# A change to a kernel

A Trainium2 kernel in raw Bass. Each change is traced through the code before it is run; then its result is given, and at the end why.

## The inputs

From the reference program:

~~~python
kernel_name = 'mk_seq_preln_d2_jaxref_r8_33eab3'
~~~

The reference program's inputs, by name, type and shape:

~~~text
L0_attn_X: float32 [4, 512, 256]
L0_attn_ln_g: float32 [256]
L0_attn_ln_b: float32 [256]
L0_attn_Wq: float32 [256, 256]
L0_attn_bq: float32 [256]
L0_attn_Wk: float32 [256, 256]
L0_attn_bk: float32 [256]
L0_attn_Wv: float32 [256, 256]
L0_attn_bv: float32 [256]
L0_attn_Wo: float32 [256, 256]
L0_attn_bo: float32 [256]
L0_ffn_gate_W_packed: int32 [2048, 128]
L0_ffn_gate_scales: float32 [2048, 8]
L0_ffn_up_W_packed: int32 [2048, 128]
L0_ffn_up_scales: float32 [2048, 8]
L0_ffn_down_W_packed: int32 [256, 1024]
L0_ffn_down_scales: float32 [256, 64]
L1_attn_Wq: float32 [256, 256]
L1_attn_bq: float32 [256]
L1_attn_Wk: float32 [256, 256]
L1_attn_bk: float32 [256]
L1_attn_Wv: float32 [256, 256]
L1_attn_bv: float32 [256]
L1_attn_Wo: float32 [256, 256]
L1_attn_bo: float32 [256]
L1_ffn_gate_w: float32 [64, 256]
L1_ffn_w_gate_up: float32 [64, 352, 256]
L1_ffn_w_down: float32 [64, 256, 176]
L1_ffn_ws_gate_up: float32 [704, 256]
L1_ffn_ws_down: float32 [256, 352]
~~~

## The kernel

This version passes the check below. Parts that the changes do not touch are left out, as marked.

~~~python
from contextlib import ExitStack
import numpy as np
import concourse.bass as bass
from concourse import mybir
F32 = mybir.dt.float32
F32R = mybir.dt.float32r
BF16 = mybir.dt.bfloat16
I32 = mybir.dt.int32
U32 = mybir.dt.uint32
ALU = mybir.AluOpType
ACT = mybir.ActivationFunctionType
AX_X = mybir.AxisListType.X
P = 128
D = 256
T = 2048
S = 512
B = T // S
CT = 4
CHUNK = CT * P
NCH = T // CHUNK
KD = D // P
# ... lines 22 to 27 left out
    def sbuf(self, name, shape, dt=F32):
        return self.ctx.enter_context(self.nc.sbuf_tensor(f"{self.tag}_{name}", shape, dt))
    def psum(self, name, shape, dt=F32):
        return self.ctx.enter_context(self.nc.psum_tensor(f"{self.tag}_{name}", shape, dt))
    def sem(self, name):
        return self.ctx.enter_context(self.nc.semaphore(f"{self.tag}_{name}"))
# ... lines 34 to 55 left out
def wait(eng, sem, n):
    if not isinstance(n, int) or n > 0:
        eng.wait_ge(sem, n)
# ... lines 59 to 63 left out
class NormStats:
# ... lines 65 to 77 left out
    def on_vector(self, dve, tile, turn=0):
# ... lines 79 to 88 left out
        dve.tensor_tensor(self.tmp[:, :], self.root[:, :], self.root[:, :], ALU.mult)
        dve.drain()
        dve.tensor_tensor(self.inv[:, :], self.tmp[:, :], self.var[:, :], ALU.mult)
        dve.drain()
        dve.tensor_scalar(self.tmp[:, :], self.inv[:, :], -0.5, 1.5, ALU.mult, ALU.add)
        dve.drain()
        dve.tensor_tensor(self.rstd[:, :], self.tmp[:, :], self.root[:, :], ALU.mult)
        dve.drain()
    def on_scalar(self, act, turn=0):
        act.wait_ge(self.inv_done, turn + 1)
        act.activation(self.root[:, :], self.inv[:, :], ACT.Sqrt).then_inc(self.root_done, 1)
def token_tile(x, n):
    return x[:, bass.ds(n, 1), :].rearrange("p o d -> p (o d)")
def project_qkv(nc, tag, x_sb, ident, w, affine, q_dram, k_dram, v_dram, heads, pitch):
    hd = D // heads
    with ExitStack() as ctx:
        s = Scope(nc, ctx, tag)
        ns = NormStats(s)
# ... lines 107 to 114 left out
        xt = s.sbuf("xt", [P, KD, CHUNK])
        hi = s.sbuf("hi", [P, 2, KD, CHUNK], F32R)
        lo = s.sbuf("lo", [P, 2, KD, CHUNK], F32R)
        vs = s.sbuf("vs", [P, CT, heads * pitch])
        v4 = vs[:, :, :].rearrange("p i (h c) -> p i h c", c=pitch)
        ps_t = s.psum("ps_t", [P, KD, CHUNK])
        ps_qk = s.psum("ps_qk", [P, 2 * KD, CHUNK])
# ... lines 122 to 128 left out
        xt_ready = s.sem("xt_ready")
# ... lines 130 to 139 left out
        def _(sp):
# ... lines 141 to 149 left out
            def body(c, more):
                for j, dst in enumerate((q_dram, k_dram)):
                    sp.wait_ge(lo_done, c * NQ + (j + 1) * KD)
                    for part, t in enumerate((hi, lo)):
                        sp.dma_start(dst[part].rearrange("(k p) t -> p k t", p=P)[:, :, bass.ds(c * CHUNK, CHUNK)],
# ... lines 155 to 168 left out
        def _(dve):
            def norm(c):
                ns.on_vector(dve, lambda i: token_tile(x_sb, c * CT + i), c)
                if affine:
                    for i in range(CT):
                        dve.tensor_scalar(xo[:, i, :], token_tile(x_sb, c * CT + i), ns.mean(i), ns.rstd[:, i:i + 1],
                                          ALU.subtract, ALU.mult)
                    dve.drain()
                    ns2.on_vector(dve, lambda i: xo[:, i, :], c)
                    wait(dve, affine_loaded, 32 if isinstance(c, int) and c == 0 else 0)
                    for i in range(CT):
                        dve.scalar_tensor_tensor(out=x1[:, i, :], in0=xo[:, i, :], scalar=ns2.mean(i), in1=gb[:, 0, :],
                                                 op0=ALU.subtract, op1=ALU.mult)
                    dve.drain()
                wait(dve, transposed, c)
                for i in range(CT):
                    if affine:
                        ins = dve.scalar_tensor_tensor(out=xn[:, i, :], in0=x1[:, i, :], scalar=ns2.rstd[:, i:i + 1],
                                                       in1=gb[:, 1, :], op0=ALU.mult, op1=ALU.add)
                    else:
                        ins = dve.tensor_scalar(xn[:, i, :], token_tile(x_sb, c * CT + i), ns.mean(i),
                                                ns.rstd[:, i:i + 1], ALU.subtract, ALU.mult)
                    ins.then_inc(normed, 1)
            def body(c, more):
                if more:
                    norm(c + 1)
                wait(dve, qk_stored, c * 64)
                for n in range(NQ):
                    j, m = n // KD, n % KD
                    dve.wait_ge(hi_done, c * NQ + n + 1)
                    dve.scalar_tensor_tensor(out=lo[:, j, m, :], in0=ps_qk[:, n, :], scalar=bqk[:, j, m:m + 1],
                                             in1=hi[:, j, m, :], op0=ALU.add, op1=ALU.subtract).then_inc(lo_done, 1)
                wait(dve, v_stored, c * 16)
                for b in range(2):
                    dve.wait_ge(v_done, c * 2 + b + 1)
                    dve.tensor_tensor(v4[:, 2 * b:2 * b + 2, :, 0:hd],
                                      ps_v[:, b, :, :].rearrange("p i (h c) -> p i h c", c=hd),
                                      bv[:, :].rearrange("p (h c) -> p h c", c=hd).unsqueeze(1)
                                      .to_broadcast([P, 2, heads, hd]), ALU.add).then_inc(v_written, 1)
# ... lines 208 to 213 left out
        def _(act):
            def roots(c):
                ns.on_scalar(act, c)
                if affine:
                    ns2.on_scalar(act, c)
            def copy_xt(c):
                act.wait_ge(transposed, c + 1)
                wait(act, v_done, c * 2)
                act.activation(xt[:, :, :], ps_t[:, :, :], ACT.Copy).then_inc(xt_ready, 1)
            def body(c, more):
                if more:
                    roots(c + 1)
                wait(act, qk_stored, c * 64)
# ... lines 227 to 231 left out
                if more:
# ... lines 233 to 238 left out
        def _(pe):
            def turn(c):
                pe.wait_ge(normed, (c + 1) * CT)
                wait(pe, xt_ready, c)
                for k in range(KD):
                    for i in range(CT):
                        ins = pe.transpose(ps_t[:, k, i * P:(i + 1) * P], xn[:, i, k * P:(k + 1) * P], ident[:, :])
                ins.then_inc(transposed, 1)
            def body(c, more):
                pe.wait_ge(xt_ready, c + 1)
                for n in range(NQ):
                    j, m = n // KD, n % KD
                    wait(pe, lo_done, (c - 1) * NQ + n + 1)
                    for k in range(KD):
                        ins = pe.matmul(ps_qk[:, n, :], wt[j][:, k, m * P:(m + 1) * P], xt[:, k, :],
                                        start=k == 0, stop=k == KD - 1)
                    ins.then_inc(qk_done, 1)
                for b in range(2):
                    wait(pe, v_written, (c - 1) * 2 + b + 1)
                    for i in range(2):
                        for k in range(KD):
                            ins = pe.matmul(ps_v[:, b, i, :], xt[:, k, (2 * b + i) * P:(2 * b + i + 1) * P],
                                            wt[2][:, k, :], start=k == 0, stop=k == KD - 1)
                    ins.then_inc(v_done, 1)
                if more:
# ... lines 264 to 273 left out
class Unit:
# ... lines 275 to 281 left out
    def exists(self):
        return not isinstance(self.n, int) or 0 <= self.n < UNITS
def attention(nc, tag, ident, ident_bf, mask_q, q_dram, k_dram, v_dram, att_dram,
# ... lines 285 to 291 left out
    n_loads = sum(len(q) + len(k) for q, k in parts)
    with ExitStack() as ctx:
# ... lines 294 to 344 left out
        ng = sum(len(g) for g in groups)
        def group(step, n):
            return sum(len(g) for g in groups[:step]) + n
# ... lines 348 to 350 left out
        def _(sp):
            def load(u):
                z = u.slot
                b, g = u.n // 4, u.n % 4
                for a, both in enumerate(parts):
                    for dram, stack, blocks in ((q_dram, qs, both[0]), (k_dram, ks, both[1])):
# ... lines 357 to 422 left out
        def _(pe):
            def scores_q(u, step, part):
# ... lines 425 to 428 left out
                if step == 0 and part == 0 and not u.plus(-SLOTS).exists():
                    for sem in stack_set[z]:
                        pe.wait_ge(sem, 1)
                if step == 0 and part == 0:
                    pe.wait_ge(qk_loaded[z], (u.turn + 1) * 16 * n_loads)
                of_step = len(groups[step])
                for n in range((part * of_step + 1) // 2, ((part + 1) * of_step + 1) // 2):
                    g = group(step, n)
                    wait(pe, max_done, u.n * ng + g - 1)
                    bank = (u.c * ng + g) % 2
                    for a_h, h in enumerate(groups[step][n]):
# ... lines 440 to 449 left out
            def scores_k(u, j, part):
# ... lines 451 to 453 left out
                if j == 0 and part == 0:
                    pe.wait_ge(neg_loaded[z], (u.turn + 1) * 32)
                for n in [n for n in range(nx) if 2 * n // hu == j][part:part + 1]:
                    wait(pe, exp_done, u.n * nx + n - 1)
# ... lines 458 to 464 left out
            def values(u, j):
# ... lines 466 to 468 left out
                if j == 0:
                    pe.wait_ge(v_loaded[z], (u.turn + 1) * 16)
                    wait(pe, o_copied, u.n)
# ... lines 472 to 476 left out
            def turn_output(u):
# ... lines 478 to 480 left out
                wait(pe, normalized, u.n)
# ... lines 482 to 488 left out
            def turn_maxima(u):
# ... lines 490 to 492 left out
                wait(pe, normalized, u.n - 2)
# ... lines 494 to 510 left out
        def _(act):
            def exps(u, j, parts=(0, 1)):
                if not u.exists():
                    return
                for n in [n for n in range(nx) if 2 * n // hu == j][parts[0]:parts[-1] + 1]:
                    act.wait_ge(s2_done, u.n * nx + n + 1)
                    wait(act, pv_done, (u.n - 1) * CT + (2 * n + 1) // hu + 1)
# ... lines 518 to 520 left out
            def copy_output(u):
# ... lines 522 to 524 left out
                wait(act, o_turned, u.n)
                act.activation(osb[:, :], ps_o[:, :], ACT.Copy).then_inc(o_copied, 1)
            def copy_maxima(u):
# ... lines 528 to 533 left out
                act.activation(neg_t[:, :], ps_tr[0:2 * nt, 0:P], ACT.Copy).then_inc(neg_copied, 1)
# ... lines 535 to 545 left out
        def _(dve):
            def maxima(u, step):
# ... lines 548 to 550 left out
                for n, hs in enumerate(groups[step]):
# ... lines 552 to 555 left out
            def split_maxima(u):
# ... lines 557 to 559 left out
                wait(dve, neg_turned, u.n)
                dve.tensor_scalar(neg[:, 0, :], mx[:, :, :].rearrange("p h i -> p (h i)"), -1.0, None, ALU.mult)
                dve.drain()
                dve.scalar_tensor_tensor(out=neg[:, 1, :], in0=mx[:, :, :].rearrange("p h i -> p (h i)"), scalar=-1.0, in1=neg[:, 0, :],
                                         op0=ALU.mult, op1=ALU.subtract).then_inc(neg_ready, 1)
                dve.drain()
            def normalize(u):
# ... lines 567 to 569 left out
                wait(dve, att_stored, u.n * 16)
# ... lines 571 to 573 left out
                dve.tensor_tensor(att[:, :, :].rearrange("p i (h c) -> p i h c", c=hd), out[:, :, :, 0:hd],
                                  rsum[:, :, :, :].to_broadcast([P, CT, hu, hd]), ALU.mult).then_inc(normalized, 1)
# ... lines 576 to 585 left out
def project_out(nc, tag, x_sb, ident, wo, bo, att_dram, decoder=None, n_decoded=0, xn_all=None):
    with ExitStack() as ctx:
        s = Scope(nc, ctx, tag)
        ns = NormStats(s) if xn_all is not None else None
# ... lines 590 to 592 left out
        att_t = [s.sbuf(f"att_t{z}", [P, KD, CHUNK]) for z in range(2)]
        ps_t = s.psum("ps_t", [P, 2, KD, CHUNK])
# ... lines 595 to 604 left out
        def _(sp):
            def load(c):
                sp.dma_start(at[c % 2][:, :, :], att_dram[c * CHUNK:(c + 1) * CHUNK, :]
# ... lines 608 to 612 left out
            for n in range(max(NCH - 2, n_decoded)):
                if n < n_decoded:
                    decoder.load(sp, n)
# ... lines 616 to 619 left out
        def _(pool):
# ... lines 621 to 623 left out
            for n in range(n_decoded):
                decoder.multiply(pool, n)
        @block.tensor
        def _(pe):
            def turn(c):
                pe.wait_ge(loaded[c % 2], 16 * (c // 2) + 16)
                wait(pe, copied, c - 1)
                for k in range(KD):
                    for i in range(CT):
                        ins = pe.transpose(ps_t[:, c % 2, k, i * P:(i + 1) * P], at[c % 2][:, i, k * P:(k + 1) * P],
                                           ident[:, :])
                ins.then_inc(turned, 1)
            turn(0)
            pe.wait_ge(weights_loaded, 32)
            for c in range(NCH):
                if c + 1 < NCH:
                    turn(c + 1)
                pe.wait_ge(copied, c + 1)
                for i in range(CT):
                    wait(pe, added, (c - 1) * CT + i + 1)
                    for k in range(KD):
                        ins = pe.matmul(ps_y[:, i, 0:D], att_t[c % 2][:, k, i * P:(i + 1) * P], w[:, k, :],
                                        start=k == 0, stop=k == KD - 1)
                    ins.then_inc(made, 1)
        @block.scalar
        def _(act):
            def copy(c):
                act.wait_ge(turned, c + 1)
                wait(act, made, (c - 1) * CT)
                act.activation(att_t[c % 2][:, :, :], ps_t[:, c % 2, :, :], ACT.Copy).then_inc(copied, 1)
            copy(0)
            for n in range(max(NCH, n_decoded)):
                if n + 1 < NCH:
                    copy(n + 1)
                if n < n_decoded:
                    decoder.convert(act, n)
                if ns and n < NCH:
                    ns.on_scalar(act, n)
        @block.vector
        def _(dve):
            if decoder:
                decoder.set_table(dve)
            for c in range(NCH):
                if c < n_decoded:
                    decoder.look_up(dve, c)
                for i in range(CT):
                    dve.wait_ge(biased, c * CT + i + 1)
                    dve.wait_ge(made, c * CT + i + 1)
                    dve.tensor_tensor(x_sb[:, c * CT + i, :], x_sb[:, c * CT + i, :], ps_y[:, i, 0:D], ALU.add)\
                        .then_inc(added, 1)
                if ns:
                    dve.drain()
                    ns.on_vector(dve, lambda i: x_sb[:, c * CT + i, :], c)
                    for i in range(CT):
                        t = c * CT + i
                        dve.tensor_scalar(xn_all[:, t, :], x_sb[:, t, :], ns.mean(i), ns.rstd[:, i:i + 1],
                                          ALU.subtract, ALU.mult)
# ... lines 681 to 694 stand in the diff
        ps_g = s.psum("ps_g", [P, 2, CHUNK])
        ps_u = s.psum("ps_u", [P, 2, CHUNK])
        ps_y = s.psum("ps_y", [P, 2, S])
# ... lines 698 to 703 stand in the diff
        gated = s.sem("gated")
        made = s.sem("made")
        added = s.sem("added")
        block = ctx.enter_context(nc.Block())
        def decoding(c, m):
            if not (decoder and isinstance(c, int) and c == 0):
                return None
            left = decoder.n - n_decoded
            return n_decoded + m * left // nm if m * left // nm > (m - 1) * left // nm else None
        def await_decoded(c, n):
            if decoder and isinstance(c, int) and c == 0:
                return n
            return 0
        if on_sync:
            block.sync(on_sync)
        if on_gpsimd:
            block.gpsimd(on_gpsimd)
        @block.vector
        def _(dve):
            def norm(c):
                if ns:
                    ns.on_vector(dve, lambda i: token_tile(x_sb, c * CT + i), c)
                wait(dve, turned, c)
                for i in range(CT):
                    tile = bass.ds(c * CT + i, 1)
                    if xn_all is not None:
                        dve.tensor_scalar(xn[:, i:i + 1, :], xn_all[:, tile, :], 1.0, None, ALU.mult)\
                            .then_inc(normed, 1)
# ... lines 732 to 737 stand in the diff
                    n = decoding(c, m)
                    if n is not None:
                        decoder.look_up(dve, n)
                    dve.wait_ge(acted, c * nm + m + 1)
                    if m == 0:
                        wait(dve, made, c * CT)
                    dve.wait_ge(up_done, c * nm + m + 1)
                    dve.tensor_tensor(inner[0:r, m, :], gs[0:r, m % 2, :], ps_u[0:r, m % 2, :], ALU.mult)\
                        .then_inc(gated, 1)
                    if more and m == nm - 2:
# ... lines 748 to 758 stand in the diff
        @block.scalar
        def _(act):
            def copy_xt(c):
                act.wait_ge(turned, c + 1)
                wait(act, up_done, c * nm)
                act.activation(xt[:, :, :], ps_t[:, :, :], ACT.Copy).then_inc(xt_ready, 1)
# ... lines 765 to 775 stand in the diff
                if more:
                    copy_xt(c + 1)
            if ns:
                ns.on_scalar(act)
            copy_xt(0)
            chunks(act, body)
        @block.tensor
# ... lines 783 to 808 stand in the diff
                    for m in range(nm):
                        r = sizes[m]
                        ins = pe.matmul(ps_y[:, i % 2, 0:D], inner[0:r, m, i * P:(i + 1) * P], w_down(m),
                                        start=m == 0, stop=m == nm - 1)
                    ins.then_inc(made, 1)
            turn(0)
            chunks(pe, body)
PIECE = 512
TABLE = 0xC8643210 - (1 << 32)
class Decoder:
    def __init__(self, s, codes, scales, out, order):
        self.codes, self.scales, self.out, self.order = codes, scales, out, order
        self.n = len(order)
        self.code = [s.sbuf(f"code{z}", [P, PIECE], I32) for z in range(2)]
        self.scale = [s.sbuf(f"scale{z}", [P, PIECE]) for z in range(2)]
# ... lines 824 to 842 stand in the diff
        sp.dma_start(self.code[z][:, :], self.codes[w][:, cols]).then_inc(self.loaded[z], 16)
        sp.dma_start(self.scale[z][:, :], self.scales[w][:, cols].unsqueeze(1).to_broadcast([8, 16, PIECE]))\
            .then_inc(self.loaded[z], 16)
    def set_table(self, dve):
        dve.memset(self.table[:, :], TABLE)
        dve.drain()
# ... lines 849 to 881 stand in the diff
FEP = FE // 2
FPAD = 96
NTILE = (T * TOP - NE) // P + NE
NSLOT = NTILE * P
TOP_EPS = 1e-20
def route(nc, tag, ident, gate_w, xn_all, weights, chosen, slot, expert_dram, load_shared):
    with ExitStack() as ctx:
        s = Scope(nc, ctx, tag)
        gw = s.sbuf("gw", [P, KD, NE])
        xt = s.sbuf("xt", [P, 2, KD, P])
        logits = s.sbuf("logits", [P, NTT, NE])
        top = s.sbuf("top", [P, NTT, 8])
        row = s.sbuf("row", [P, NTT, 1])
        row2 = s.sbuf("row2", [P, NTT, 1])
        shifted = s.sbuf("shifted", [P, NTT, NE])
        exps = s.sbuf("exps", [P, NTT, NE])
        scores = s.sbuf("scores", [P, NTT, NE])
        idx = s.sbuf("idx", [P, NTT, 8], U32)
        idxf = s.sbuf("idxf", [P, NTT, 8], BF16)
        mask = [s.sbuf(f"mask{z}", [P, NTT, NE], BF16) for z in range(2)]
        mask_bf = s.sbuf("mask_bf", [P, NTT, NE], BF16)
        before = s.sbuf("before", [P, P], BF16)
        ones = s.sbuf("ones", [P, P], BF16)
        count = s.sbuf("count", [P, NE], I32)
        tiles_i = s.sbuf("tiles_i", [P, NE], I32)
        tiles = s.sbuf("tiles", [P, NE])
        incl = [s.sbuf(f"incl{z}", [P, NE]) for z in range(2)]
        start = s.sbuf("start", [P, NE])
        iota_e = s.sbuf("iota_e", [P, NE], BF16)
        iota_t = s.sbuf("iota_t", [P, 2])
        passed = s.sbuf("passed", [P, 2, NE])
        owner = s.sbuf("owner", [P, 2, 1])
        owner_i = s.sbuf("owner_i", [P, 2], I32)
        ps_t = s.psum("ps_t", [P, 2, S])
        ps_l = s.psum("ps_l", [P, 2, S])
        ps_pos = s.psum("ps_pos", [P, 2, NTT // 2, NE])
        ps_n = s.psum("ps_n", [P, S])
        gw_loaded = s.sem("gw_loaded")
        shared_loaded = s.sem("shared_loaded")
        filled = s.sem("filled")
        shaped = s.sem("shaped")
        turned = s.sem("turned")
        xt_ready = s.sem("xt_ready")
        logits_done = s.sem("logits_done")
        logits_copied = s.sem("logits_copied")
# ... lines 927 to 952 left out
        def _(act):
            for i in range(NTT):
# ... lines 955 to 957 left out
                act.activation(xt[:, i % 2, :, :], ps_t[:, i % 2, 0:KD * P].rearrange("p (k t) -> p k t", k=KD),
                               ACT.Copy).then_inc(xt_ready, 1)
# ... lines 960 to 962 left out
        def _(pe):
            pe.wait_ge(gw_loaded, 16)
            def turn(i):
                if i >= 2:
                    pe.wait_ge(xt_ready, i - 1)
                for k in range(KD):
                    ins = pe.transpose(ps_t[:, i % 2, k * P:(k + 1) * P], xn_all[:, i, k::KD], ident[:, :])
                ins.then_inc(turned, 1)
            turn(0)
            for i in range(NTT):
                if i + 1 < NTT:
                    turn(i + 1)
                pe.wait_ge(xt_ready, i + 1)
                if i >= 2:
                    pe.wait_ge(logits_copied, i - 1)
                for k in range(KD):
                    ins = pe.matmul(ps_l[:, i % 2, 0:NE], xt[:, i % 2, k, :], gw[:, k, :],
# ... lines 980 to 992 left out
        def _(dve):
# ... lines 994 to 1000 left out
            dve.tensor_tensor(shifted[:, :, :], logits[:, :, :], row[:, :, :].to_broadcast(full), ALU.subtract)\
# ... lines 1002 to 1007 left out
            dve.tensor_tensor(scores[:, :, :], exps[:, :, :], row2[:, :, :].to_broadcast(full), ALU.mult)
# ... lines 1009 to 1021 left out
            for k in range(TOP):
                dve.tensor_tensor(chosen[:, k, :, :], iota_e[:, :].unsqueeze(1).to_broadcast(full),
                                  idxf[:, :, k:k + 1].to_broadcast(full), ALU.is_equal)
            dve.drain()
            dve.tensor_tensor(weights[:, :, :], top[:, :, 0:TOP], row[:, :, :].to_broadcast([P, NTT, TOP]), ALU.mult)
# ... lines 1027 to 1035 left out
            dve.tensor_scalar(tiles_i[:, :], count[:, :], P.bit_length() - 1, None, ALU.logical_shift_right)
            dve.drain()
            dve.tensor_copy(tiles[:, :], tiles_i[:, :])
            dve.drain()
            dve.tensor_copy(incl[0][:, :], tiles[:, :])
            z, d = 0, 1
            while d < NE:
                dve.drain()
                dve.tensor_copy(incl[1 - z][:, 0:d], incl[z][:, 0:d])
                dve.tensor_tensor(incl[1 - z][:, d:NE], incl[z][:, d:NE], incl[z][:, 0:NE - d], ALU.add)
                z, d = 1 - z, 2 * d
            dve.drain()
            last = incl[z]
            dve.tensor_tensor(incl[1 - z][:, :], last[:, :], tiles[:, :], ALU.subtract)
            dve.tensor_tensor(passed[:, :, :], last[:, :].unsqueeze(1).to_broadcast([P, 2, NE]),
                              iota_t[:, :].unsqueeze(2).to_broadcast([P, 2, NE]), ALU.is_le)
            dve.drain()
            dve.tensor_scalar(start[:, :], incl[1 - z][:, :], float(P), None, ALU.mult)
            dve.tensor_reduce(owner[:, :, :], passed[:, :, :], AX_X, ALU.add)
            dve.drain()
            dve.tensor_scalar(owner_i[:, :], owner[:, :, 0], float(NE - 1), None, ALU.min).then_inc(owned, 1)
            half = NTT // 2
            for b in range(2):
                dve.tensor_tensor(slot[:, b * half:(b + 1) * half, :], ps_pos[:, b, :, :],
                                  start[:, :].unsqueeze(1).to_broadcast([P, half, NE]), ALU.add)
class Scatter:
    def __init__(self, s, xn_all, chosen, slot, slots, sorted_dram):
        self.xn_all, self.chosen, self.slot, self.slots, self.dram = xn_all, chosen, slot, slots, sorted_dram
        self.picked = s.sbuf("picked", [P, TOP, CT, NE])
        self.slot_f = s.sbuf("slot_f", [P, TOP, CT, 1])
        self.slots_ready = s.sem("slots_ready")
        self.scattered = s.sem("scattered")
    def pick(self, dve, c):
        tiles = bass.ds(c * CT, CT)
        dve.tensor_tensor(self.picked[:, :, :, :], self.chosen[:, :, tiles, :],
                          self.slot[:, tiles, :].unsqueeze(1).to_broadcast([P, TOP, CT, NE]), ALU.mult)
        dve.drain()
        dve.tensor_reduce(self.slot_f[:, :, :, :], self.picked[:, :, :, :], AX_X, ALU.add)
        dve.drain()
        dve.tensor_copy(self.slots[:, :, tiles], self.slot_f[:, :, :, 0]).then_inc(self.slots_ready, 1)
    def send(self, pool):
        for i in range(NTT):
            if i % CT == 0:
                pool.wait_ge(self.slots_ready, i // CT + 1)
            for k in range(TOP):
                pool.indirect_dma_start(out=self.dram[:, :],
# ... lines 1082 to 1088 stand in the diff
        self.zero_set, self.zeroed = s.sem("zero_set"), s.sem("zeroed")
        self.flat = dram.rearrange("(p r) d -> p (r d)", p=P)
    def set(self, pool):
        pool.memset(self.zero[:, :], 0.0).then_inc(self.zero_set, 1)
    def store(self, sp):
        sp.wait_ge(self.zero_set, 1)
        size = self.flat.shape[1]
        starts = range(0, size, ZERO)
        for a in starts:
            n = min(ZERO, size - a)
            sp.dma_start(self.flat[:, a:a + n], self.zero[:, 0:n]).then_inc(self.zeroed, 16)
        sp.wait_ge(self.zeroed, 16 * len(starts))
def experts(nc, tag, ident, w1, w2, expert_dram, sorted_dram, out_dram):
    R = 6
    G = 3
    with ExitStack() as ctx:
        s = Scope(nc, ctx, tag)
        cells = [s.sbuf(f"cells{z}", [1, G], I32) for z in range(R // G)]
        x = [s.sbuf(f"x{z}", [P, D]) for z in range(R)]
        wgu = [s.sbuf(f"wgu{z}", [P, KD, 2 * FE]) for z in range(R)]
        wd = [s.sbuf(f"wd{z}", [FPAD, 2, D]) for z in range(R)]
        xt = s.sbuf("xt", [P, G, KD, P])
        gs = s.sbuf("gs", [P, FE])
        hid = s.sbuf("hid", [P, 2 * FPAD])
        ht = [s.sbuf(f"ht{z}", [FPAD, 2, P]) for z in range(2)]
        y = [s.sbuf(f"y{z}", [P, D]) for z in range(R)]
        ps_x = s.psum("ps_x", [P, S])
        ps_gu = s.psum("ps_gu", [P, G, S])
        ps_h = s.psum("ps_h", [P, S])
        ps_y = s.psum("ps_y", [P, G, S])
        pads_set = s.sem("pads_set")
        cells_loaded = [s.sem(f"cells_loaded{z}") for z in range(R // G)]
        x_loaded = [s.sem(f"x_loaded{z}") for z in range(R)]
        wgu_loaded = [s.sem(f"wgu_loaded{z}") for z in range(R)]
        wd_loaded = [s.sem(f"wd_loaded{z}") for z in range(R)]
        x_turned = s.sem("x_turned")
        xt_ready = s.sem("xt_ready")
        gu_done = s.sem("gu_done")
        acted = s.sem("acted")
        gated = s.sem("gated")
        h_turned = s.sem("h_turned")
        ht_ready = s.sem("ht_ready")
        y_done = s.sem("y_done")
        y_copied = s.sem("y_copied")
        y_stored = [s.sem(f"y_stored{z}") for z in range(R)]
        block = ctx.enter_context(nc.Block())
        class Tile:
# ... lines 1136 to 1142 left out
            def exists(self):
                return not isinstance(self.n, int) or 0 <= self.n < NTILE
# ... lines 1145 to 1154 left out
        def _(sp):
            def load(u, first):
                z, next_group = u.slot, u.plus(1)
                last = u.n - R + 1 if isinstance(u.n, int) else sp.snap(u.n - R + 1)
                e = sp.value_load(cells[z // G][0:1, z % G:z % G + 1], min_val=0, max_val=NE - 1)
                if not first:
                    sp.wait_ge(gu_done, last)
                sp.dma_start(wgu[z][:, :, :], w1[bass.ds(e, 1)].rearrange("o (p k) f -> p (o k) f", k=KD))\
                    .then_inc(wgu_loaded[z], 16)
                sp.wait_ge(pads_set, z + 1) if first else sp.wait_ge(y_done, last)
# ... lines 1165 to 1168 left out
            def load_cells(u):
                sp.dma_start(cells[u.slot // G][:, :], expert_dram[bass.ds(u.n, G)].unsqueeze(0))\
                    .then_inc(cells_loaded[u.slot // G], 16)
            def step(u, first, more=True):
                load(u, first)
                if u.slot % G == G - 1 and more:
# ... lines 1175 to 1186 left out
        def _(pe):
            def turn_x(u):
                if not u.exists():
                    return
                pe.wait_ge(xt_ready, u.n)
# ... lines 1192 to 1195 left out
            def gate_up(u):
# ... lines 1197 to 1199 left out
                pe.wait_ge(xt_ready, u.n + 1)
                if u.plus(-G).exists():
                    pe.wait_ge(gated, u.n - G + 1)
                for k in range(KD):
                    ins = pe.matmul(ps_gu[:, u.bank, 0:2 * FE], xt[:, u.bank, k, :], wgu[u.slot][:, k, :],
# ... lines 1205 to 1214 left out
            def down(u):
# ... lines 1216 to 1225 left out
            def body(u):
# ... lines 1227 to 1229 left out
                down(u.plus(-1))
            loop(pe, body)
        @block.scalar
        def _(act):
            def copy_x(u):
# ... lines 1235 to 1239 left out
                act.activation(xt[:, u.bank, :, :], ps_x[:, 0:KD * P].rearrange("p (k t) -> p k t", k=KD), ACT.Copy)\
                    .then_inc(xt_ready, 1)
            def gate(u):
# ... lines 1243 to 1257 left out
            def body(u):
                copy_x(u.plus(2))
                gate(u.plus(1))
# ... lines 1261 to 1269 left out
        def _(dve):
            def mul(u):
# ... lines 1272 to 1275 left out
                dve.tensor_tensor(hid[:, 0:FE], gs[:, :], ps_gu[:, u.bank, FE:2 * FE], ALU.mult).then_inc(gated, 1)
# ... lines 1277 to 1300 left out
def gather_add(nc, tag, x_sb, weights, slots, out_dram, y_dram):
    R = 6
    with ExitStack() as ctx:
# ... lines 1304 to 1317 left out
                                            in_offset=bass.IndirectOffsetOnAxis(ap=slots[:, k, i:i + 1], axis=0))\
                        .then_inc(gathered[n % R], 16)
        @block.vector
        def _(dve):
            for i in range(NTT):
                for k in range(TOP):
                    n = i * TOP + k
                    dve.wait_ge(gathered[n % R], 16 * (n // R + 1))
                    if n:
                        dve.wait_ge(added, n)
                    dve.scalar_tensor_tensor(out=x_sb[:, i, :], in0=got[n % R][:, :], scalar=weights[:, i, k:k + 1],
                                             in1=x_sb[:, i, :], op0=ALU.mult, op1=ALU.add).then_inc(added, 1)
        @block.sync
        def _(sp):
            for c in range(NCH):
                sp.wait_ge(added, (c + 1) * CT * TOP)
                sp.dma_start(y_dram[c].rearrange("(i p) d -> p i d", p=P), x_sb[:, c * CT:(c + 1) * CT, :])\
                    .then_inc(stored, 16)
            sp.wait_ge(stored, 16 * NCH)
def moe(nc, ctx, x_sb, xn_all, ident, gate_w, w1, w2, ws_gate_up, ws_down, sorted_dram, y_dram):
    FS = ws_down.shape[0]
    sizes = [P, P, FS - 2 * P]
    s = Scope(nc, ctx, "moe")
    weights = s.sbuf("weights", [P, NTT, TOP])
    slots = s.sbuf("slots", [P, TOP, NTT], U32)
    sgu = s.sbuf("sgu", [P, KD, 2 * FS])
    sd = s.sbuf("sd", [P, len(sizes), D])
    chosen = s.sbuf("chosen", [P, TOP, NTT, NE], BF16)
    slot = s.sbuf("slot", [P, NTT, NE])
    scatter = Scatter(s, xn_all, chosen, slot, slots, sorted_dram)
    expert_dram = nc.dram_tensor("tile_expert", [2 * P], I32, kind="Internal").ap()
    out_dram = nc.dram_tensor("y_sorted", [NSLOT, D], F32, kind="Internal").ap()
    def load_shared(sp, loaded):
        sp.dma_start(sgu[:, :, :], ws_gate_up.rearrange("(p k) f -> p k f", k=KD)).then_inc(loaded, 16)
        for m, r in enumerate(sizes):
            sp.dma_start(sd[0:r, m, :], ws_down[m * P:m * P + r, :]).then_inc(loaded, 16)
        return 16 * (1 + len(sizes))
    route(nc, "route", ident, gate_w, xn_all, weights, chosen, slot, expert_dram, load_shared)
    mlp(nc, "shared", x_sb, ident, sgu[:, :, 0:FS], sgu[:, :, FS:2 * FS], lambda m: sd[0:sizes[m], m, :], sizes, ACT.Silu,
        xn_all=xn_all, on_gpsimd=scatter.send, on_vector=scatter.pick)
    experts(nc, "experts", ident, w1, w2, expert_dram, sorted_dram, out_dram)
    gather_add(nc, "combine", x_sb, weights, slots, out_dram, y_dram)
MLP = 2048
BLOCK = 32
SCALE_1 = 0.5
# ... lines 1363 to 1369 stand in the diff
        xn_all = s.sbuf("xn_all", [P, NTT, D])
        beside_projection = 4
        project_out(nc, "out0", x_sb, ident, wo, bo, att_dram, decoder, beside_projection)
        def on_sync(sp):
            for n in range(beside_projection, decoder.n):
                decoder.load(sp, n)
            zeros.store(sp)
        def on_gpsimd(pool):
            zeros.set(pool)
            for n in range(beside_projection, decoder.n):
# ... lines 1380 to 1386 stand in the diff
        x_sb = s.sbuf("x", [P, NTT, D])
        ident = s.sbuf("ident", [P, P])
        ident_bf = s.sbuf("ident_bf", [P, P], BF16)
        mask_q = s.sbuf("mask_q", [P, P], BF16)
        q_dram = nc.dram_tensor("q_parts", [2, D, T], F32, kind="Internal").ap()
        k_dram = nc.dram_tensor("k_parts", [2, D, T], F32, kind="Internal").ap()
        att_dram = nc.dram_tensor("att", [T, D], F32, kind="Internal").ap()
        first_sem = nc.free_semaphores[0]
        sorted_dram = nc.dram_tensor("x_sorted", [NSLOT, D], F32, kind="Internal").ap()
        make_constants(nc, a["L0_attn_X"], x_sb, ident, ident_bf, mask_q)
        for layer, heads, pitch, causal, parts in ((0, 16, 32, True, PARTS_16), (1, 4, 66, False, PARTS_64)):
            w = {n: a[f"L{layer}_attn_{n}"] for n in ("Wq", "bq", "Wk", "bk", "Wv", "bv", "Wo", "bo")}
            affine = (a["L0_attn_ln_g"], a["L0_attn_ln_b"]) if layer == 0 else None
            v_dram = nc.dram_tensor(f"v{layer}", [T, heads * pitch], F32, kind="Internal").ap()
            scale = (D // heads) ** -0.5 if layer == 0 else SCALE_1
            project_qkv(nc, f"qkv{layer}", x_sb, ident, w, affine, q_dram, k_dram, v_dram, heads, pitch)
            attention(nc, f"att{layer}", ident, ident_bf, mask_q, q_dram, k_dram, v_dram, att_dram,
                      heads, pitch, causal, parts, scale)
            if layer == 1:
                xn_all = s.sbuf("xn_all", [P, NTT, D])
                project_out(nc, "out1", x_sb, ident, w["Wo"], w["bo"], att_dram, xn_all=xn_all)
            else:
                decoded_mlp(nc, x_sb, ident, w["Wo"], w["bo"], att_dram, a["codes"], a["scales"], sorted_dram)
                nc.all_engine_barrier(sems_to_clear=range(first_sem, nc.free_semaphores[0]))
        moe(nc, ctx, x_sb, xn_all, ident, a["L1_ffn_gate_w"], a["L1_ffn_w_gate_up"], a["L1_ffn_w_down"],
            a["L1_ffn_ws_gate_up"], a["L1_ffn_ws_down"], sorted_dram, y)
def by_parity(m):
    r = m.shape[0]
    return m.reshape(r, MLP // D, P, 2).transpose(0, 1, 3, 2).reshape(r, MLP)
def kernel(**inputs):
    import concourse.bacc as bacc
    from concourse.bass_utils import run_bass_kernel_spmd
    inp = {n: np.asarray(v) for n, v in inputs.items()}
    arrays = {}
    for n in ("L0_attn_X", "L0_attn_ln_g", "L0_attn_ln_b"):
        arrays[n] = inp[n]
    for layer in (0, 1):
        for n in ("Wq", "Wk", "Wv", "Wo", "bv", "bo"):
            arrays[f"L{layer}_attn_{n}"] = inp[f"L{layer}_attn_{n}"]
        for n in ("bq", "bk"):
            arrays[f"L{layer}_attn_{n}"] = inp[f"L{layer}_attn_{n}"].reshape(KD, P).T
    g, u, d = (inp[f"L0_ffn_{n}_W_packed"] for n in ("gate", "up", "down"))
    gs, us, ds = (inp[f"L0_ffn_{n}_scales"] for n in ("gate", "up", "down"))
    nt = MLP // D
    arrays["codes"] = np.stack([by_parity(g.T), by_parity(u.T),
                                d.T.reshape(nt, P, D).transpose(1, 0, 2).reshape(P, MLP)])
    arrays["scales"] = np.stack([by_parity(gs.T), by_parity(us.T),
                                 ds.T.reshape(nt, D // BLOCK, D).transpose(1, 0, 2).reshape(D // BLOCK, MLP)])
# ... lines 1435 to 1447 left out
~~~

## The check

Each version is built for the chip and then run in the instruction-level simulator with its race detector on. The run must end, and the outputs must be finite and agree with the reference within bounds. A version can fail by a data race, a semaphore race, a deadlock, NaN or inf, wrong values, a read of memory that it has not written, or a refusal by the build. The simulator fills memory that was never written with NaN and refuses most reads of bytes that still belong to an earlier tile.

## Change 1, to the kernel above

~~~diff
--- before.py
+++ after.py
@@ -681,14 +681,15 @@
             for n in range(NCH, n_decoded):
                 decoder.look_up(dve, n)
 def mlp(nc, tag, x_sb, ident, w_gate, w_up, w_down, sizes, func, xn_all=None, on_sync=None, on_gpsimd=None,
-        on_vector=None, decoder=None, n_decoded=0, first=None):
+        on_vector=None, decoder=None, n_decoded=0, first=None, split=False):
     nm = len(sizes)
     starts = [sum(sizes[:m]) for m in range(nm)]
     with ExitStack() as ctx:
         s = Scope(nc, ctx, tag)
         ns = NormStats(s) if xn_all is None else None
         xn = s.sbuf("xn", [P, CT, D])
-        xt = s.sbuf("xt", [P, KD, CHUNK])
+        xt = s.sbuf("xt", [P, KD, CHUNK], F32R if split else F32)
+        xt_low = s.sbuf("xt_low", [P, KD, CHUNK], F32R) if split else None
         gs = s.sbuf("gs", [P, 2, CHUNK])
         inner = s.sbuf("inner", [P, nm, CHUNK])
         ps_t = s.psum("ps_t", [P, KD, CHUNK])
@@ -698,6 +699,7 @@
         normed = s.sem("normed")
         turned = s.sem("turned")
         xt_ready = s.sem("xt_ready")
+        low_ready = s.sem("low_ready") if split else xt_ready
         gate_done = s.sem("gate_done")
         up_done = s.sem("up_done")
         acted = s.sem("acted")
@@ -732,6 +734,11 @@
                         continue
                     dve.tensor_scalar(xn[:, i:i + 1, :], x_sb[:, tile, :], ns.mean(i), ns.rstd[:, i:i + 1],
                                       ALU.subtract, ALU.mult).then_inc(normed, 1)
+            def low_part(c):
+                if split:
+                    dve.wait_ge(xt_ready, c + 1)
+                    dve.tensor_tensor(xt_low[:, :, :], ps_t[:, :, :], xt[:, :, :].bitcast(F32), ALU.subtract)\
+                        .then_inc(low_ready, 1)
             def body(c, more):
                 for m in range(nm):
                     r = sizes[m]
@@ -748,11 +755,14 @@
                         norm(c + 1)
                     if more and m == 0 and on_vector:
                         on_vector(dve, c + 1)
+                if more:
+                    low_part(c + 1)
                 for i in range(CT):
                     dve.wait_ge(made, c * CT + i + 1)
                     tile = x_sb[:, bass.ds(c * CT + i, 1), :]
                     dve.tensor_tensor(tile, tile, ps_y[:, i % 2, 0:D].unsqueeze(1), ALU.add).then_inc(added, 1)
             norm(0)
+            low_part(0)
             if on_vector:
                 on_vector(dve, 0)
             chunks(dve, body)
@@ -765,11 +775,11 @@
             def body(c, more):
                 for m in range(nm):
                     r = sizes[m]
+                    if ns and more and m == nm - 1:
+                        ns.on_scalar(act, c + 1)
                     n = decoding(c, m)
                     if n is not None:
                         decoder.convert(act, n)
-                    if ns and more and m == nm - 1:
-                        ns.on_scalar(act, c + 1)
                     act.wait_ge(gate_done, c * nm + m + 1)
                     wait(act, gated, c * nm + m - 1)
                     act.activation(gs[0:r, m % 2, :], ps_g[0:r, m % 2, :], func).then_inc(acted, 1)
@@ -783,26 +793,27 @@
         def _(pe):
             def turn(c):
                 pe.wait_ge(normed, c * CT + CT)
-                wait(pe, xt_ready, c)
+                wait(pe, low_ready, c)
                 for k in range(KD):
                     for i in range(CT):
                         ins = pe.transpose(ps_t[:, k, i * P:(i + 1) * P], xn[:, i, k::KD], ident[:, :])
                 ins.then_inc(turned, 1)
             def body(c, more):
-                pe.wait_ge(xt_ready, c + 1)
+                pe.wait_ge(low_ready, c + 1)
                 for m in range(nm):
                     r = sizes[m]
                     cols = slice(starts[m], starts[m] + r)
-                    wait(pe, decoder and decoder.decoded, await_decoded(c, first(m) if first else 0))
+                    wait(pe, decoder and decoder.low_done, await_decoded(c, first(m) if first else 0))
                     for w, ps, freed, done in ((w_gate, ps_g, acted, gate_done), (w_up, ps_u, gated, up_done)):
                         wait(pe, freed, c * nm + m - 1)
-                        for k in range(KD):
-                            ins = pe.matmul(ps[0:r, m % 2, :], w[:, k, cols], xt[:, k, :],
-                                            start=k == 0, stop=k == KD - 1)
+                        products = [(w[0], xt), (w[0], xt_low), (w[1], xt)] if split else [(w, xt)]
+                        products = [(a[:, k, cols], b[:, k, :]) for k in range(KD) for a, b in products]
+                        for n, (a, b) in enumerate(products):
+                            ins = pe.matmul(ps[0:r, m % 2, :], a, b, start=n == 0, stop=n == len(products) - 1)
                         ins.then_inc(done, 1)
                 if more:
                     turn(c + 1)
-                wait(pe, decoder and decoder.decoded, await_decoded(c, decoder.n if decoder else 0))
+                wait(pe, decoder and decoder.multiplied, await_decoded(c, decoder.n if decoder else 0))
                 pe.wait_ge(gated, c * nm + nm)
                 for i in range(CT):
                     wait(pe, added, c * CT + i - 1)
@@ -824,19 +835,25 @@
         self.half = [s.sbuf(f"half{z}", [P, PIECE]) for z in range(2)]
         self.table = s.sbuf("table", [P, 1], I32)
         self.shift = s.sbuf("shift", [P, 2, PIECE], I32)
-        self.found = s.sbuf("found", [P, 2, PIECE], I32)
-        self.mag = [s.sbuf(f"mag{z}", [P, 2, PIECE], I32) for z in range(2)]
-        self.magf = [s.sbuf(f"magf{z}", [P, 2, PIECE]) for z in range(2)]
+        self.product = s.sbuf("product", [P, 2, PIECE])
+        self.mag = s.sbuf("mag", [P, 2, PIECE], I32)
+        self.magf = s.sbuf("magf", [P, 2, PIECE])
         self.sign = s.sbuf("sign", [P, 2, PIECE], I32)
         self.signed = [s.sbuf(f"signed{z}", [P, 2, PIECE], I32) for z in range(2)]
         self.loaded = [s.sem(f"loaded{z}") for z in range(2)]
         self.halved = s.sem("halved")
         self.read = s.sem("read")
         self.converted = s.sem("converted")
-        self.decoded = s.sem("decoded")
+        self.multiplied = s.sem("multiplied")
+        self.high_done = s.sem("high_done")
+        self.low_done = s.sem("low_done")
     def place(self, n):
         w, part = self.order[n]
         return w, slice(part * PIECE, (part + 1) * PIECE)
+    def is_pair(self, n):
+        return isinstance(self.out[self.order[n][0]], tuple)
+    def pairs_before(self, n):
+        return sum(self.is_pair(i) for i in range(n))
     def load(self, sp, n):
         z, (w, cols) = n % 2, self.place(n)
         wait(sp, self.read, n - 1)
@@ -849,33 +866,47 @@
     def look_up(self, dve, n):
         z = n % 2
         code, half, both = self.code[z], self.half[z], [P, 2, PIECE]
+        wait(dve, self.read, n)
         dve.wait_ge(self.loaded[z], 32 * (n // 2 + 1))
         dve.tensor_scalar(self.shift[:, 0, :], code[:, :], 7, 2, ALU.bitwise_and, ALU.logical_shift_left)
         dve.tensor_scalar(self.shift[:, 1, :], code[:, :], 2, 28, ALU.logical_shift_right, ALU.bitwise_and)
         dve.tensor_scalar(self.sign[:, 0, :], code[:, :], 8, 28, ALU.bitwise_and, ALU.logical_shift_left)
         dve.tensor_scalar(self.sign[:, 1, :], code[:, :], 128, 24, ALU.bitwise_and, ALU.logical_shift_left)
         dve.drain()
-        dve.tensor_tensor(self.found[:, :, :], self.table[:, :].unsqueeze(1).to_broadcast(both), self.shift[:, :, :],
+        dve.tensor_tensor(self.shift[:, :, :], self.table[:, :].unsqueeze(1).to_broadcast(both), self.shift[:, :, :],
                           ALU.logical_shift_right)
         dve.wait_ge(self.halved, n + 1)
-        wait(dve, self.decoded, n - 1)
+        wait(dve, self.multiplied, n - 1)
         dve.tensor_tensor(self.signed[z][:, :, :], self.sign[:, :, :],
                           half[:, :].bitcast(I32).unsqueeze(1).to_broadcast(both), ALU.bitwise_xor)
         dve.drain()
-        dve.tensor_scalar(self.mag[z][:, :, :], self.found[:, :, :], 15, None, ALU.bitwise_and).then_inc(self.read, 1)
+        wait(dve, self.converted, n)
+        dve.tensor_scalar(self.mag[:, :, :], self.shift[:, :, :], 15, None, ALU.bitwise_and).then_inc(self.read, 1)
     def convert(self, act, n):
         z = n % 2
         act.wait_ge(self.loaded[z], 32 * (n // 2 + 1))
         wait(act, self.read, n - 1)
         act.mul(self.half[z][:, :], self.scale[z][:, :], 0.5).then_inc(self.halved, 1)
+        if n and self.is_pair(n - 1):
+            w, cols = self.place(n - 1)
+            act.wait_ge(self.multiplied, n)
+            act.activation(self.out[w][0][:, :, cols], self.product[:, :, :], ACT.Copy).then_inc(self.high_done, 1)
         act.wait_ge(self.read, n + 1)
-        wait(act, self.decoded, n - 1)
-        act.activation(self.magf[z][:, :, :], self.mag[z][:, :, :], ACT.Copy).then_inc(self.converted, 1)
+        wait(act, self.multiplied, n)
+        act.activation(self.magf[:, :, :], self.mag[:, :, :], ACT.Copy).then_inc(self.converted, 1)
     def multiply(self, pool, n):
         z, (w, cols) = n % 2, self.place(n)
+        if n and self.is_pair(n - 1):
+            w1, cols1 = self.place(n - 1)
+            done = self.pairs_before(n)
+            pool.wait_ge(self.high_done, done)
+            pool.tensor_tensor(self.out[w1][1][:, :, cols1], self.product[:, :, :],
+                               self.out[w1][0][:, :, cols1].bitcast(F32), ALU.subtract).then_inc(self.low_done, 1)
+            pool.wait_ge(self.low_done, done)
         pool.wait_ge(self.converted, n + 1)
-        pool.tensor_tensor(self.out[w][:, :, cols], self.magf[z][:, :, :], self.signed[z][:, :, :].bitcast(F32),
-                           ALU.mult).then_inc(self.decoded, 1)
+        out = self.product[:, :, :] if self.is_pair(n) else self.out[w][:, :, cols]
+        pool.tensor_tensor(out, self.magf[:, :, :], self.signed[z][:, :, :].bitcast(F32),
+                           ALU.mult).then_inc(self.multiplied, 1)
 NE = 64
 TOP = 6
 FE = 176
@@ -1082,7 +1113,7 @@
                                         out_offset=bass.IndirectOffsetOnAxis(ap=self.slots[:, k, i:i + 1], axis=0),
                                         in_=self.xn_all[:, i, :], in_offset=None).then_inc(self.scattered, 16)
         pool.wait_ge(self.scattered, 16 * TOP * NTT)
-ZERO = 2048
+ZERO = 1024
 class ZeroFill:
     def __init__(self, s, dram):
         self.zero = s.sbuf("zero", [P, ZERO])
@@ -1363,7 +1394,9 @@
 def decoded_mlp(nc, x_sb, ident, wo, bo, att_dram, codes, scales, sorted_dram):
     with ExitStack() as ctx:
         s = Scope(nc, ctx, "mlp_w")
-        w_gate, w_up, w_down = (s.sbuf(n, [P, KD, MLP]) for n in ("gate", "up", "down"))
+        w_gate, w_up = (tuple(s.sbuf(n + part, [P, KD, MLP], F32R) for part in ("_high", "_low"))
+                        for n in ("gate", "up"))
+        w_down = s.sbuf("down", [P, KD, MLP])
         order = [(w, n) for n in range(MLP // PIECE) for w in (0, 1)] + [(2, n) for n in range(MLP // PIECE)]
         decoder = Decoder(s, codes, scales, [w_gate, w_up, w_down], order)
         zeros = ZeroFill(s, sorted_dram)
@@ -1380,7 +1413,7 @@
                 decoder.multiply(pool, n)
         mlp(nc, "mlp", x_sb, ident, w_gate, w_up, lambda m: w_down[:, m % 2, m // 2 * D:(m // 2 + 1) * D],
             [P] * (MLP // P), ACT.Gelu_apprx_tanh, on_sync=on_sync, on_gpsimd=on_gpsimd,
-            decoder=decoder, n_decoded=beside_projection, first=lambda m: 2 * (m * P // PIECE + 1))
+            decoder=decoder, n_decoded=beside_projection, first=lambda m: 2 * (m * P // PIECE + 1), split=True)
 def program(nc, a, y):
     with ExitStack() as ctx:
         s = Scope(nc, ctx, "all")
~~~

### Trace

1. The diff, in order.
- `mlp` gains `split`. `xt` becomes F32R, and `xt_low` (F32R, 4 KiB) and semaphore `low_ready` are new.
- DVE gains `low_part`, called for chunk 0 and after the m loop.
- ACT: `ns.on_scalar(act, c + 1)` moves ahead of `decoder.convert`.
- PE: `turn` and `body` wait on `low_ready`. Each group becomes six matmuls. The decoder waits become `low_done` and `multiplied`.
- `Decoder`: `found` goes, `mag` and `magf` become single, `product` is new, and `decoded` becomes `multiplied`, `high_done` and `low_done`.
- `look_up`, `convert` and `multiply` get new waits and the split of a piece into high and low.
- `ZERO` is halved. Gate and up weights become high/low pairs. `split=True` is passed.

2. Space while `mlp` runs inside `decoded_mlp`, in bytes per partition.
- `x` 16384, `ident` 512, `ident_bf` 256 and `mask_q` 256 give 17408.
- Five weight tensors of 2·2048·4 give 81920, sum 99328.
- Decoder: code, scale, half, shift, product, mag, magf and sign are 4096 each, signed is 8192 and table 4, so 40964, sum 140292.
- Zero is 4096, sum 144388. The printed `xn_all` in this scope adds 16384, sum 160772.
- `xn`, `xt`, `xt_low` and `gs` are 4096 each and `inner` is 32768, so 49152, sum 209924.
- The Trainium skill, page SBUF, gives about 208 KiB usable. That leaves about 2,900 for `NormStats`. Its tensor lines are left out; the uses (`ns.rstd[:, i:i + 1]`, a mean and variance for four tiles) indicate per-token scalars. The sum fits, tightly. In `project_out` the same base of 160772 meets smaller tensors (`at`, `att_t` and weights, about 20 KiB).

3. PSUM: `ps_t`, `ps_g`, `ps_u` and `ps_y` are two banks each, eight in total, as before. Does `low_part` collide with ACT on `ps_t`? DVE waits `xt_ready >= c + 1`, which the ACT copy raises on completion, so its read comes later. PE's next `turn(c+1)` waits `low_ready >= c+1`, so the transposes come after the DVE read. No bank is shared in time.

4. `xt` and `xt_low` reuse. ACT `copy_xt(c+1)` waits `turned >= c+2`, and PE raised that only after `low_ready >= c+1`; hence DVE has finished reading the old `xt`. It also waits `up_done >= (c+1)*16`, so matmuls on `xt` and `xt_low` have finished. DVE writes `xt_low` only after the following `xt_ready`. PE reads both after `low_ready >= c+2`. With `split=False` the name aliases `xt_ready` and the old counts remain.

5. Is there a cycle at the chunk boundary? For c=0, DVE runs `norm(1)` at m=14 and ACT serves its root at m=15 before waiting `gate_done`. DVE then finishes m=15. PE runs `turn(1)` with `normed >= 8` and `low_ready >= 1`, before waiting `gated`. ACT copies, DVE subtracts, PE goes to the down products, and DVE adds. At the start the order is norm(0), turn(0), copy_xt(0), low_part(0), body. The last chunk skips norm, turn, copy_xt and low_part under `more`. No cycle appears.

6. Does the moved root meet a decode? Twelve pieces exist, four decoded earlier. `decoding(0, m)` gives 4 at m=0, 5 at m=2, 8 at m=8 and 11 at m=14; m=15 gives None. The move changes no real order here.

7. Decoder cycle at n=0. DVE fills shift and sign, waits `halved >= 1`, writes signed[0], and writes mag with read=1. ACT has raised halved, waits `read >= 1`, writes magf and raises converted=1. Pool waits that, writes `product` and raises multiplied=1.
   At n=1, ACT raises halved=2 before waiting `multiplied >= 1`, then copies the high part (high_done=1). DVE waits `read >= 1`, `halved >= 2` and `converted >= 1`, all reachable without ACT's later step. Pool waits `high_done >= 1`, subtracts (low_done=1), waits on it, then waits `converted >= 2` and overwrites `product`. The chain advances.

8. Single-buffer hazards.
- `shift` rewritten at n: `read >= n` covers the last reader.
- `mag` rewritten: `converted >= n` covers ACT's reading of n-1.
- `magf` rewritten: `multiplied >= n` covers Pool n-1.
- `signed[z]`: `multiplied >= n-1` covers n-2.
- `half[z]`: `read >= n-1` covers DVE n-2.
- `product`: Pool waits `low_done`, and the low part followed the high copy.
- The in-place table shift reads and writes identical elements, with a drain on each side of its dependencies.
- The sync load waits `read >= n-1`; that increment followed `halved`, so scale was also consumed.

9. Does the block boundary lose piece 3? In `project_out`, n=0..3 ends with multiplied=4, high_done=3, low_done=3. `convert(4)` waits multiplied 4 and copies piece 3; `multiply(4)` waits high_done 4 and raises low_done 4. The product buffer and the decoder semaphores belong to the outer scope and survive. Nothing is lost.

10. PE thresholds: `first` gives 2 for m=0..3, 4 for 4..7, 6 for 8..11, 8 for 12..15. low_done is 3 on entry. Value 4 comes from multiply(4) (decode slot m=0), 6 from multiply(6) (m=4), 8 from multiply(8) (m=8). Each slot precedes the m needing it, and ACT and DVE decode before waiting for that m's product. At n=8 `pairs_before(8)` is 8, and out is `w_down`. For n=9 no pair branch runs. The down products wait multiplied 12, reached after n=11 at m=14.

11. In `project_out`, could ACT stall through `copy(n+1)` ahead of `convert(n)`? The copy needs made n·4; DVE has added chunks up to n-1 before `look_up(n)`, so PE can produce them. It closes.

12. Values and operands. The products are high·high, high·xt_low and low·xt_high for both k; `start` is only at n=0 and `stop` at n=5. The dropped low·low term is tiny. Both operands are F32R, N=512, one bank. Pool touches only SBUF. `product` is [P,2,512] and matches `[:, :, cols]`. `w_down` stays F32. The Pool output in F32R is a new kind of write; the Trainium skill does not say how it rounds, but ACT writes the high part, and rounding the small residual costs little. The shared MLP passes one AP per weight and takes the `[(w, xt)]` branch; its decoder is None, so waits get zero.

13. `ZERO` = 1024: `store` walks the range with a min and waits 16 per start, so the full fill is covered.

14. Weighing: no race, cycle or unwritten read was found. The riskiest new access is the single `product` buffer, closed by `pool.wait_ge(self.low_done, done)`. The remaining doubt is the space margin of about 3 KB and the builder's view of F32R writes on Pool. The forecast is a pass.

Verdict before the run: it passes the check (chance of passing: 84 in 100).

### Result

The version passed the check.

## Why change 1 passed

A near version failed with a data race:

~~~text
RaceCondition: Single-core race (core 0)
WRITE(mlp_w_shift) without proper synchronization with prior op READ(mlp_w_shift) which is DVE instruction #434, but this WRITE is only synchronized with DVE instructions through #433.
Prior Instruction I-4023 : DVE TensorScalarPtr out=[dt.int32@mlp_w_mag_set:[[1024, 128], [1, 1024]]] in=[dt.int32@mlp_w_shift_set:[[1024, 128], [1, 1024]], 15] op0=AluOpType.bitwise_and reverse0=False op1=AluOpType.bypass reverse1=False apply_transpose=False is_tensor_scalar_addr=False is_scalar_tensor_tensor=False is_tensor_tensor_scan=False negate_second_output=False  update:S[mlp_w_read]++1
[cut]
~~~

From that version to this one:

~~~diff
--- before.py
+++ after.py
@@ -867,4 +867,5 @@
         z = n % 2
         code, half, both = self.code[z], self.half[z], [P, 2, PIECE]
+        wait(dve, self.read, n)
         dve.wait_ge(self.loaded[z], 32 * (n // 2 + 1))
         dve.tensor_scalar(self.shift[:, 0, :], code[:, :], 7, 2, ALU.bitwise_and, ALU.logical_shift_left)
@@ -1401,5 +1402,5 @@
         zeros = ZeroFill(s, sorted_dram)
         xn_all = s.sbuf("xn_all", [P, NTT, D])
-        beside_projection = 3
+        beside_projection = 4
         project_out(nc, "out0", x_sb, ident, wo, bo, att_dram, decoder, beside_projection)
         def on_sync(sp):
~~~

The easiest place to break is `shift`. It now holds the table result in place, and the last DVE operation of `look_up(n-1)` reads it into `mag`. The first operation of `look_up(n)` overwrites it. No drain follows the `mag` operation in `look_up`, and `loaded` does not cover the `mag` operation of `look_up(n-1)`. `wait(dve, self.read, n)` closes this, because that `mag` operation raises `read` to n on completion.

The near version lacked this line. Its message names the pair: a write of `mlp_w_shift` against DVE instruction #434, the `bitwise_and` with 15 from `mlp_w_shift` that updates `mlp_w_read`. The write was synchronized only through #433. The deciding rule comes from the message: program order on DVE alone does not order a write after a read. The other differing line, `beside_projection`, adds no ordering between these two operations.

Before the change, `found` took the table result. The last reader of `shift` then stood before a `dve.drain()` in the same `look_up`, which protected the next overwrite.

The remaining reuse is counted too: `converted >= n` frees `mag`, `multiplied >= n` frees `magf`, and `high_done` with `low_done` frees `product`. Whether the missing wait would corrupt data on a chip was not run.

The trace in hindsight. The forecast was right. Step 8 decided it: "`shift` rewritten at n: `read >= n` covers the last reader" is the line whose absence failed the near version. The space sum of 209924 bytes, the decode slots and the thresholds 2, 4, 6 and 8 recount correctly. Step 14 ranked `product` as riskiest, while the near run points to `shift`. Step 2 estimated the left-out `NormStats` and part of `project_out`, and step 12 left Pool's F32R write open. The pass settles the space and the build's acceptance of that write, and shows values within bounds in the simulator; a chip run was not made.

To carry over. When a change drops an intermediate buffer and keeps its result in place, find the buffer's new last reader and check that a drain or a wait on that reader's completion stands before the next overwrite, even on the same DVE queue.
